# A change to a kernel

A Trainium2 kernel in raw Bass. Each change is traced through the code before it is run; then its result is given, and at the end why.

## The inputs

From the reference program:

~~~python
kernel_name = 'mk_prb_d1_jaxref_r8_1b6516'
~~~

The reference program's inputs, by name, type and shape:

~~~text
L0_attn_hidden_states: float32 [8, 256, 256]
L0_attn_W_in: float32 [256, 8512]
L0_attn_conv_w: float32 [4352, 4]
L0_attn_conv_b: float32 [4352]
L0_attn_A: float32 [64]
L0_attn_D: float32 [64]
L0_attn_dt_bias: float32 [64]
L0_attn_norm_w: float32 [4096]
L0_attn_W_out: float32 [4096, 256]
L0_ffn_W1: float32 [6, 1024, 256]
L0_ffn_B1: float32 [6, 1024]
L0_ffn_W2: float32 [6, 256, 1024]
L0_ffn_B2: float32 [6, 256]
L0_ffn_LN_G: float32 [5, 256]
L0_ffn_LN_B: float32 [5, 256]
~~~

## The kernel

This version passes the check below. Parts that the changes do not touch are left out, as marked.

~~~python
from collections import namedtuple
from contextlib import ExitStack
import concourse.bass as bass
from concourse import mybir
F32 = mybir.dt.float32
F32R = mybir.dt.float32r
ALU = mybir.AluOpType
ACT = mybir.ActivationFunctionType
P = 128
SEQ = 256
NSEQ = 8
TOK = NSEQ * SEQ
TILES = TOK // P
DM = 256
KD = DM // P
DI = 4096
NCT = DI // P
PAIRS = NCT // 2
# ... lines 19 to 22 left out
BLK = 512
NB = TOK // BLK
TPB = BLK // P
SPB = BLK // SEQ
# ... lines 27 to 34 left out
def build(nc, hidden, w_bcdt, conv_bc, dt_par, w_xz, conv_par, d_par, w_out,
          w1, w2, b2, ln_g, ln_b, ln_cols, ident_in, mask_in, out):
    cs_dram = nc.dram_tensor("cs_rows", [NH, TOK], F32, kind="Internal").ap()
    xn_dram = nc.dram_tensor("xn_rows", [TOK, DM], F32, kind="Internal").ap()
    tiled = lambda ap: ap.rearrange("(t p) d -> p t d", p=P)
    with ExitStack() as ctx:
        def sb(name, shape, dt=F32, stack=ctx):
            return stack.enter_context(nc.sbuf_tensor(name, shape, dt))
        ident = sb("ident", [P, P])
        xhi = sb("xhi", [P, KD, TOK], F32R)
        xlo = sb("xlo", [P, KD, TOK], F32R)
        acc = sb("acc", [P, TILES, DM])
# ... lines 47 to 49 left out
        with ExitStack() as mixer:
# ... lines 51 to 57 left out
            srow = sb("srow", [P, 2, HPT, TOK // 2], stack=mixer)
            srow_in = [mixer.enter_context(nc.semaphore(f"srow_in{i}")) for i in range(2)]
            xt = sb("xt", [P, 2, TOK], stack=mixer)
            zt = sb("zt", [P, 2, TOK], stack=mixer)
            stages = Stages(*[mixer.enter_context(nc.semaphore(name)) for name in Stages._fields])
            tokpar = sb("tokpar", [P, TILES, NH], stack=mixer)
            prepare(nc, hidden, xn_dram, w_bcdt, conv_bc, dt_par, mask_in, cs_dram, ident_in, ident,
                    xhi, xlo, acc, gmat, tokpar, w_xz, wraw, whi, wlo, w_in,
                    conv_par, conv, conv_in, srow, srow_in, xt, zt, stages, tiled)
            mix(nc, w_xz, conv_par, d_par, w_out, w1, cs_dram, ident, xhi, xlo, acc, gmat, tokpar,
                wraw, whi, wlo, w_in, conv, conv_in, srow, srow_in, xt, zt, stages,
# ... lines 69 to 71 left out
def prepare(nc, hidden, xn_dram, w_bcdt, conv_bc, dt_par, mask_in, cs_dram, ident_in, ident,
            xhi, xlo, acc, gmat, tokpar, w_xz, wraw, whi, wlo, w_in,
            conv_par, conv, conv_in, srow, srow_in, xt, zt, stages, tiled):
    with ExitStack() as ctx:
        sb = lambda name, shape, dt=F32: ctx.enter_context(nc.sbuf_tensor("prep_" + name, shape, dt))
        sem = lambda name: ctx.enter_context(nc.semaphore("prep_" + name))
        hid = sb("hid", [P, TILES, DM])
# ... lines 79 to 85 left out
        par = sb("par", [P, 2])
        bc_hi = sb("bc_hi", [P, KD, 3 * P], F32R)
        bc_lo = sb("bc_lo", [P, KD, 3 * P], F32R)
        bct = sb("bct", [P, 2, TOK])
        v = sb("v", [P, TOK])
        u = sb("u", [P, TOK])
        w = sb("w", [P, TOK])
        dtcs = sb("dtcs", [P, TOK])
# ... lines 94 to 97 left out
        bank = [ctx.enter_context(nc.psum_tensor(f"prep_bank{i}", [P, BLK], F32)) for i in range(8)]
# ... lines 99 to 143 left out
        def _(sp):
# ... lines 145 to 151 left out
            for dst, src in ((par, dt_par), (cbc, conv_bc), (mask, mask_in)):
                sp.dma_start(dst[:], src).then_inc(consts_in, 16)
# ... lines 154 to 167 left out
        def _(pool):
# ... lines 169 to 171 left out
            for b in range(NB):
# ... lines 173 to 175 left out
                if b == 1:
                    pool.wait_ge(bc_hi_done, 1)
                    pool.tensor_tensor(bc_lo[:], bc_raw, bc_hi[:].bitcast(F32),
                                       ALU.subtract).then_inc(bc_split, 1)
            for c in range(2):
                pool.wait_ge(w_hi_done, c + 1)
                pool.tensor_tensor(wlo[:, c].rearrange("p k m -> p (k m)"), wraw[:, c],
                                   whi[:, c].rearrange("p k m -> p (k m)").bitcast(F32),
                                   ALU.subtract).then_inc(w_lo_done, 1)
            pool.memset(ones[:], 1.0).then_inc(ones_set, 1)
            pool.memset(acc[:], 0.0).then_inc(ones_set, 1)
            for b in range(NB):
                c = slice(b * BLK, (b + 1) * BLK)
                pool.wait_ge(ln_done, b + 1)
                pool.tensor_tensor(u[:, c], w[:, c], u[:, c], ALU.subtract).then_inc(log_done, 1)
# ... lines 191 to 200 left out
        def _(pe):
# ... lines 202 to 231 left out
            def g(s):
# ... lines 233 to 235 left out
                dst = bank[4 + s % 2]
                o = s * SEQ
                pe.matmul(dst[:, 0:SEQ], bct[:, 0, o:o + P], bct[:, 1, o:o + SEQ],
                          start=True, stop=True)
                pe.matmul(dst[:, SEQ:LW], bct[:, 0, o + P:o + SEQ], bct[:, 1, o + P:o + SEQ],
# ... lines 241 to 265 left out
        def _(act):
            def conv0(n):
                m, b = n // NB, n % NB
                act.wait_ge(proj_done, NB + n + 1)
                act.activation(bct[:, m, b * BLK:(b + 1) * BLK], bank[(NB + n) % 8][:], ACT.Identity,
                               bias=cbc[:, m, TAPS:TAPS + 1],
                               scale=cbc[:, m, TAPS - 1:TAPS]).then_inc(conv0_done, 1)
            for b in range(NB):
                if b == 1:
                    act.wait_ge(bc_in, 16)
                    act.copy(bc_hi[:], bc_raw).then_inc(bc_hi_done, 1)
                for k in range(KD):
                    act.wait_ge(xt_done, KD * b + k + 1)
                    act.copy(xhi[:, k, b * BLK:(b + 1) * BLK], tp[b % 2][k][:]).then_inc(hi_done, 1)
            for c in range(2):
                act.wait_ge(w_in[c], 16)
                act.copy(whi[:, c].rearrange("p k m -> p (k m)"), wraw[:, c]).then_inc(w_hi_done, 1)
            act.wait_ge(consts_in, 48)
            act.wait_ge(tiny_set, 1)
            for b in range(NB):
                c = slice(b * BLK, (b + 1) * BLK)
                act.wait_ge(proj_done, b + 1)
                act.activation(u[:, c], bank[b][:], ACT.Abs, bias=par[:, 0:1]).then_inc(abs_done, 1)
                act.activation(v[:, c], bank[b][:], ACT.Relu, bias=par[:, 0:1]).then_inc(v_done, 1)
            for b in range(NB):
                c = slice(b * BLK, (b + 1) * BLK)
# ... lines 292 to 295 left out
            for b in range(NB):
                c = slice(b * BLK, (b + 1) * BLK)
# ... lines 298 to 301 left out
            for n in range(2 * NB):
                m, b = n // NB, n % NB
                if n == NB:
                    act.wait_ge(conv_in[0], 16)
                    for k in range(NB):
                        act.wait_ge(stages.px_done, k + 1)
                        act.activation(xt[:, 0, k * BLK:(k + 1) * BLK], bank[(6, 7, 0, 1)[k]][:],
                                       ACT.Identity, bias=conv[:, 0, TAPS:TAPS + 1],
                                       scale=conv[:, 0, TAPS - 1:TAPS]).then_inc(stages.conv0_done, 1)
                act.wait_ge(conv_done, n + 1)
                c = bct[:, m, b * BLK:(b + 1) * BLK]
                act.activation(c, c, ACT.Silu).then_inc(bct_done, 1)
            for b in range(NB):
                c = slice(b * BLK, (b + 1) * BLK)
# ... lines 316 to 319 left out
            for b in range(NB):
                act.wait_ge(tr_done, b + 1)
                act.copy(tokraw[:, b * TPB:(b + 1) * TPB, :],
                         bank[2 + b % 2][:].rearrange("p (t h) -> p t h", t=TPB)
                         ).then_inc(tr_copied, 1)
            for b in range(NB):
                act.wait_ge(stages.conv_done, b + 1)
                x = xt[:, 0, b * BLK:(b + 1) * BLK]
                act.activation(x, x, ACT.Silu).then_inc(stages.x_done, 1)
            for b in range(NB):
                act.wait_ge(stages.pz_done, b + 1)
                act.activation(zt[:, 0, b * BLK:(b + 1) * BLK], bank[(6, 7, 0, 1)[b]][:],
                               ACT.Silu).then_inc(stages.z_done, 1)
        @block.vector
        def _(dve):
            def lo_part(b):
                for k in range(KD):
                    dve.wait_ge(hi_done, KD * b + k + 1)
                    dve.tensor_tensor(xlo[:, k, b * BLK:(b + 1) * BLK], tp[b % 2][k][:],
                                      xhi[:, k, b * BLK:(b + 1) * BLK].bitcast(F32),
                                      ALU.subtract).then_inc(lo_done, 1)
# ... lines 341 to 350 left out
            def taps(pair):
                for k in range(1, TAPS):
                    for i in range(2):
                        n = 2 * pair + i
# ... lines 355 to 357 left out
                        else:
                            dve.wait_ge(tap_done, 4 * pair + 2 * (k - 2) + i + 1)
                        conv_tap(dve, bct[:, m, b * BLK:(b + 1) * BLK], bank[(NB + n) % 8][:],
                                 cbc[:, m, TAPS - 1 - k:TAPS - k], k
                                 ).then_inc(tap_done if k < TAPS - 1 else conv_done, 1)
            def decays(b):
                c = slice(b * BLK, (b + 1) * BLK)
                dve.wait_ge(softplus_done, b + 1)
                dve.tensor_scalar(v[HD:P, c], u[HD:P, c], par[HD:P, 1:2], -1.0, ALU.mult,
# ... lines 367 to 374 left out
            def first_taps(pair):
                done = [stages.conv0_done, stages.tap1_done, stages.tap2_done, stages.conv_done]
                for k in range(1, TAPS):
                    for b in (2 * pair, 2 * pair + 1):
                        dve.wait_ge(done[k - 1], b + 1)
                        conv_tap(dve, xt[:, 0, b * BLK:(b + 1) * BLK], bank[(6, 7, 0, 1)[b]][:],
# ... lines 381 to 386 left out
            for b in range(NB):
# ... lines 388 to 390 left out
                for t in range(b * TPB, (b + 1) * TPB):
                    dve.tensor_scalar(hid[:, t, :], hid[:, t, :], mv[:, t, 0:1], rstd[:, t:t + 1],
                                      ALU.subtract, ALU.mult).then_inc(xn_done, 1)
# ... lines 394 to 396 left out
            for b in range(NB):
                c = slice(b * BLK, (b + 1) * BLK)
                dve.wait_ge(u_done, b + 1)
                dve.tensor_scalar(w[:, c], u[:, c], 1.0, None, ALU.add).then_inc(w_done, 1)
            for b in range(NB):
                c = slice(b * BLK, (b + 1) * BLK)
                dve.wait_ge(w_done, b + 1)
                dve.scalar_tensor_tensor(u[:, c], w[:, c], -1.0, u[:, c], ALU.add,
                                         ALU.subtract).then_inc(lost_done, 1)
# ... lines 406 to 417 left out
            masked_g(3)
            first_taps(1)
            for s in range(4, NSEQ):
                masked_g(s)
def project(pe, dst, w_hi, w_lo, xhi, xlo, b):
    cols = slice(b * BLK, (b + 1) * BLK)
    passes = [(w, x, k) for k in range(KD) for w, x in ((w_hi, xhi), (w_hi, xlo), (w_lo, xhi))]
    for i, (w, x, k) in enumerate(passes):
        last = pe.matmul(dst, w[:, k, :], x[:, k, cols], start=(i == 0), stop=(i == len(passes) - 1))
    return last
def load_rows(sp, cs_dram, srow, srow_in, c, half):
    for h in range(HPT):
        sp.dma_start(srow[:, half, h, :],
                     cs_dram[bass.ds(HPT * c + h, 1), half * TOK // 2:(half + 1) * TOK // 2]
                     .partition_broadcast(P)).then_inc(srow_in[half], 16)
def conv_tap(dve, dst, src, weight, k):
    d = dst.rearrange("p (s t) -> p s t", t=SEQ)
    s = src.rearrange("p (s t) -> p s t", t=SEQ)
    return dve.scalar_tensor_tensor(d[:, :, k:SEQ], s[:, :, 0:SEQ - k], weight, d[:, :, k:SEQ],
                                    ALU.mult, ALU.add)
def wait_past(eng, sem, count):
    if not (isinstance(count, int) and count <= 0):
        eng.wait_ge(sem, count)
Tile = namedtuple('Tile', 'c par pair')
def mix(nc, w_xz, conv_par, d_par, w_out, w1, cs_dram, ident, xhi, xlo, acc, gmat, tokpar,
        wraw, whi, wlo, w_in, conv, conv_in, srow, srow_in, xt, zt, stages, w1raw, w1_in, meansq):
    DVE_G = [(0, 0)]
    POOL_G = [(b, s) for b in range(NB) for s in range(SPB) if (b, s) not in DVE_G]
    with ExitStack() as ctx:
        sb = lambda name, shape, dt=F32: ctx.enter_context(nc.sbuf_tensor("mix_" + name, shape, dt))
        ps = lambda name: ctx.enter_context(nc.psum_tensor("mix_" + name, [P, BLK], F32))
        sem = lambda name: ctx.enter_context(nc.semaphore("mix_" + name))
# ... lines 450 to 464 stand in the diff
        py = [ps(f"py{i}") for i in range(2)]
        po = [ps(f"po{i}") for i in range(2)]
        d_in = [sem(f"d_in{i}") for i in range(2)]
        o_in = sem("o_in")
        px_done, pz_done, conv0_done, tap1_done, tap2_done, conv_done, x_done, z_done = stages
        w_hi_done = sem("w_hi_done")
# ... lines 471 to 478 stand in the diff
        dec_done = sem("dec_done")
        dve_g_done = sem("dve_g_done")
        pool_g_done = sem("pool_g_done")
# ... lines 482 to 490 stand in the diff
        pool_set = sem("pool_set")
        ms_done = sem("ms_done")
# ... lines 493 to 503 stand in the diff
                    now, old = Tile(2 * q + e, e, q), Tile(2 * q + e - 1, 1 - e, q + e - 1)
                    new, next_new = Tile(2 * q + e + 1, 1 - e, q + e), Tile(2 * q + e + 2, e, q + 1)
                    step(q, e, now, old, new, next_new, first, last)
            pairs(eng, body)
        first_tile, last_tile = Tile(0, 0, 0), Tile(NCT - 1, 1, PAIRS - 1)
        def cols(b):
            return slice(b * BLK, (b + 1) * BLK)
        @block.sync
        def _(sp):
            def load(c, src, dst, sem):
                sp.dma_start(dst, src[bass.ds(c, 1)].rearrange("o p n -> (o p) n")).then_inc(sem, 16)
# ... lines 515 to 521 stand in the diff
                    c = 2 * q + e
                    ahead = not (last and e)
                    if not last:
                        wait_past(sp, w_split, c - 1)
                        load(c + 2, w_xz, wraw[:, e], w_in[e])
                        sp.wait_ge(conv_done, NB * (c + 1))
                        load(c + 2, conv_par, conv[:, e], conv_in[e])
                    if ahead:
                        wait_past(sp, yd_done, NB * c)
                        load(c + 1, d_par, dcol[:, 1 - e], d_in[1 - e])
                        for half in range(2):
                            sp.wait_ge(arg_done, SPB * (NB * c + NB // 2 * (half + 1)))
                            load_rows(sp, cs_dram, srow, srow_in, c + 1, half)
            pairs(sp, body)
        @block.gpsimd
        def _(pool):
            pool.memset(sqacc[:], 0.0).then_inc(pool_set, 1)
            pool.memset(onesq[:], 1.0).then_inc(pool_set, 1)
            pool.wait_ge(pool_set, 2)
            def w_lo(t):
                pool.wait_ge(w_hi_done, t.c - 1)
# ... lines 543 to 562 stand in the diff
                wait_past(pool, sq_added, n - NB + 1)
                pool.tensor_tensor(sqacc[:, cols(b)], sqacc[:, cols(b)], sq[:, b % 2, :],
                                   ALU.add).then_inc(sq_added, 1)
            def step(q, e, now, old, new, next_new, first, last):
                before = not (first and e == 0)
                times_g(now, 0, 1)
                if before:
                    add_square(old, 0)
                times_g(now, 1, 0)
                times_g(now, 1, 1)
                if before:
# ... lines 574 to 599 stand in the diff
        def _(pe):
            def project_x(t, b):
                if b == 0:
                    wait_past(pe, w_split, t.c - 1)
                if b >= 2:
                    pe.wait_ge(conv_done, NB * t.c + b - 1)
                else:
                    wait_past(pe, z_done, NB * t.c + b - 1)
                project(pe, pa[b % 2][:], whi[:, t.par, 0:KD], wlo[:, t.par, 0:KD], xhi, xlo,
                        b).then_inc(px_done, 1)
            def project_z(t, b):
                if b >= 2:
                    pe.wait_ge(z_done, NB * t.c + b - 1)
                else:
                    pe.wait_ge(conv_done, NB * t.c + b + 3)
                project(pe, pa[b % 2][:], whi[:, t.par, KD:], wlo[:, t.par, KD:], xhi, xlo,
                        b).then_inc(pz_done, 1)
            def tokens(t, b):
                n = NB * t.c + b
                pe.wait_ge(x_done, n + 1)
                wait_past(pe, xtok_copied, n - 1)
                for k in range(b * TPB, (b + 1) * TPB):
                    last = pe.transpose(pt[b % 2][:, k % TPB * P:(k % TPB + 1) * P],
                                        xt[:, t.par, k * P:(k + 1) * P], ident[:])
                last.then_inc(xtok_done, 1)
            def outputs(t, b, s):
                n = NB * t.c + b
                if s == 0:
                    pe.wait_ge(xtok_copied, n + 1)
                    wait_past(pe, gated, n - 1)
                if (b, s) in POOL_G:
                    pe.wait_ge(pool_g_done, len(POOL_G) * t.c + POOL_G.index((b, s)) + 1)
                else:
                    pe.wait_ge(dve_g_done, len(DVE_G) * t.c + DVE_G.index((b, s)) + 1)
                o = s * SEQ
                for j, i, m in ((0, slice(o, o + SEQ), slice(0, SEQ)),
                                (1, slice(o + P, o + SEQ), slice(SEQ, LW))):
                    for h in range(HPT):
                        hp = slice(h * HD, (h + 1) * HD)
                        last = pe.matmul(py[b % 2][hp, i], xtok[:, b % 2, 2 * s + j, hp],
                                         dec[:, b % 2, s, h, m], start=(j == 0), stop=(j == 1))
# ... lines 641 to 656 stand in the diff
                if ahead:
                    project_x(new, 0)
                    project_x(new, 1)
                tokens(now, 0)
                tokens(now, 1)
                if e == 1 and not first:
                    output_rows(q - 1, 2, 0)
                    output_rows(q - 1, 2, 1)
                if e == 0 and not first:
                    output_rows(q - 1, 0, 0)
                    output_rows(q - 1, 0, 1)
                tokens(now, 2)
                outputs(now, 0, 0)
                outputs(now, 0, 1)
                if ahead:
                    project_x(new, 2)
                    project_x(new, 3)
                outputs(now, 1, 0)
                tokens(now, 3)
                outputs(now, 1, 1)
                if e == 1 and not first:
                    output_rows(q - 1, 3, 0)
                    output_rows(q - 1, 3, 1)
                if e == 0 and not first:
                    output_rows(q - 1, 1, 0)
                    output_rows(q - 1, 1, 1)
                outputs(now, 2, 0)
                outputs(now, 2, 1)
                if ahead:
                    project_z(new, 0)
                    project_z(new, 1)
                    project_z(new, 2)
# ... lines 689 to 692 left out
            for b in range(NB):
                output_rows(PAIRS - 1, b, 0)
                output_rows(PAIRS - 1, b, 1)
            pe.wait_ge(sq_added, NB * NCT)
            for t in range(TILES):
                last = pe.matmul(pt[0][:, t:t + 1], sqacc[:, t * P:(t + 1) * P], onesq[:, 0:1],
                                 start=True, stop=True)
            last.then_inc(ms_done, 1)
        @block.scalar
        def _(act):
            def w_hi(t):
                act.wait_ge(w_in[t.par], 16 * (t.pair + 1))
                wait_past(act, pz_done, NB * (t.c - 1))
                act.copy(whi[:, t.par].rearrange("p k m -> p (k m)"), wraw[:, t.par]
                         ).then_inc(w_hi_done, 1)
            def conv0(t, b):
                n = NB * t.c + b
                if b == 0:
                    act.wait_ge(conv_in[t.par], 16 * (t.pair + 1))
                act.wait_ge(px_done, n + 1)
                wait_past(act, yd_done, n - 2 * NB + 1)
                act.activation(xt[:, t.par, cols(b)], pa[b % 2][:], ACT.Identity,
                               bias=conv[:, t.par, TAPS:TAPS + 1],
                               scale=conv[:, t.par, TAPS - 1:TAPS]).then_inc(conv0_done, 1)
            def silu_x(t, b):
                act.wait_ge(conv_done, NB * t.c + b + 1)
                act.activation(xt[:, t.par, cols(b)], xt[:, t.par, cols(b)],
                               ACT.Silu).then_inc(x_done, 1)
            def silu_z(t, b):
                act.wait_ge(pz_done, NB * t.c + b + 1)
                wait_past(act, gated, NB * (t.c - 2) + b + 1)
                act.activation(zt[:, t.par, cols(b)], pa[b % 2][:], ACT.Silu).then_inc(z_done, 1)
            def decays(t, b, s):
# ... lines 726 to 740 stand in the diff
                wait_past(act, y_done, SPB * (n - 1))
                act.copy(xtok[:, b % 2].rearrange("p t c -> p (t c)"), pt[b % 2][:]
# ... lines 743 to 755 stand in the diff
                decays(now, 0, 0)
                decays(now, 0, 1)
                if ahead:
                    conv0(new, 0)
                    conv0(new, 1)
                if before:
                    square(old, 0)
                copy_tokens(now, 0)
                decays(now, 1, 0)
                if before:
                    square(old, 1)
                decays(now, 1, 1)
# ... lines 768 to 778 stand in the diff
                    conv0(new, 3)
                if before:
                    square(old, 2)
                copy_tokens(now, 2)
                copy_tokens(now, 3)
                decays(now, 3, 0)
                decays(now, 3, 1)
                if ahead:
                    silu_x(new, 0)
# ... lines 788 to 814 stand in the diff
            def tap(t, b, k):
                before, done = [(conv0_done, tap1_done), (tap1_done, tap2_done),
                                (tap2_done, conv_done)][k - 1]
                dve.wait_ge(before, NB * t.c + b + 1)
                conv_tap(dve, xt[:, t.par, cols(b)], pa[b % 2][:],
                         conv[:, t.par, TAPS - 1 - k:TAPS - k], k).then_inc(done, 1)
            def s_by_tokens(t):
                wait_past(dve, arg_done, SPB * NB * (t.c - 1))
                dve.tensor_copy(stok[:, t.par], tokpar[:, :, bass.ds(HPT * t.c, HPT)]
                                ).then_inc(stok_done, 1)
            def exponents(t, b, s):
                m = SPB * (NB * t.c + b) + s
                half, i0 = b // 2, b % 2 * BLK + s * SEQ
                if b == 0 and s == 0:
                    dve.wait_ge(stok_done, t.c + 1)
                if b % 2 == 0 and s == 0:
                    dve.wait_ge(srow_in[half], 16 * HPT * (t.c + 1))
                wait_past(dve, y_done, m - 2 * SPB + 1)
                for h in range(HPT):
                    for j, i, k in ((0, slice(i0, i0 + SEQ), slice(0, SEQ)),
                                    (1, slice(i0 + P, i0 + SEQ), slice(SEQ, LW))):
                        tile = b * TPB + 2 * s + j
                        last = dve.tensor_scalar(dec[:, b % 2, s, h, k], srow[:, half, h, i],
                                                 stok[:, t.par, tile, h:h + 1], -CAP,
                                                 ALU.subtract, ALU.max)
                last.then_inc(arg_done, 1)
            def times_g(t, b, s):
                dve.wait_ge(dec_done, SPB * (NB * t.c + b) + s + 1)
                d = dec[:, b % 2, s]
                g = gmat[:, b * SPB + s, :].unsqueeze(1).broadcast_to([P, HPT, LW])
                dve.tensor_tensor(d, d, g, ALU.mult).then_inc(dve_g_done, 1)
            def add_dx(t, b):
                n = NB * t.c + b
                if b == 0:
                    dve.wait_ge(d_in[t.par], 16 * (t.pair + 1))
                dve.wait_ge(y_done, SPB * (n + 1))
                dve.scalar_tensor_tensor(py[b % 2][:], xt[:, t.par, cols(b)], dcol[:, t.par],
                                         py[b % 2][:], ALU.mult, ALU.add).then_inc(yd_done, 1)
            def gate(t, b):
# ... lines 854 to 867 stand in the diff
            exponents(first_tile, 0, 0)
            exponents(first_tile, 0, 1)
            exponents(first_tile, 1, 0)
            def step(q, e, now, old, new, next_new, first, last):
                before = not (first and e == 0)
                ahead = not (last and e == 1)
                exponents(now, 1, 1)
                if before:
                    add_dx(old, 3)
                times_g(now, 0, 0)
                if before:
                    gate(old, 3)
                if ahead:
                    tap(new, 0, 1)
                    tap(new, 1, 1)
                    tap(new, 0, 2)
                    tap(new, 1, 2)
                    tap(new, 0, 3)
                    tap(new, 1, 3)
                exponents(now, 2, 0)
                add_dx(now, 0)
                exponents(now, 2, 1)
                gate(now, 0)
                if e == 1 and not first:
                    add_rows(q - 1, 2, 0)
                    add_rows(q - 1, 2, 1)
                if e == 0 and not first:
                    add_rows(q - 1, 0, 0)
                    add_rows(q - 1, 0, 1)
                exponents(now, 3, 0)
                if ahead:
                    tap(new, 2, 1)
# ... lines 900 to 925 left out
            add_dx(last_tile, 3)
            gate(last_tile, 3)
            for b in range(NB):
                add_rows(PAIRS - 1, b, 0)
                add_rows(PAIRS - 1, b, 1)
# ... lines 931 to 933 left out
def mlp(nc, hidden, xn_dram, w1, w2, b2, ln_g, ln_b, ln_cols, ident, xhi, xlo, acc, out,
        w1raw, w1_in, meansq, tiled):
    with ExitStack() as ctx:
        sb = lambda name, shape, dt=F32: ctx.enter_context(nc.sbuf_tensor("mlp_" + name, shape, dt))
        ps = lambda name: ctx.enter_context(nc.psum_tensor("mlp_" + name, [P, BLK], F32))
        sem = lambda name: ctx.enter_context(nc.semaphore("mlp_" + name))
        res = sb("res", [P, TILES, DM])
        w1hi = sb("w1hi", [P, KD, HID], F32R)
        w1lo = sb("w1lo", [P, KD, HID], F32R)
        w2raw = sb("w2raw", [P, KH, DM])
        w2hi = sb("w2hi", [P, KH, DM], F32R)
        w2lo = sb("w2lo", [P, KH, DM], F32R)
        b1c = sb("b1c", [P, KH])
        gbc = sb("gbc", [P, (NL - 1) * 2 * KD])
        grow = sb("grow", [P, 3, DM])
        h = sb("h", [P, 4, BLK])
        hhi = sb("hhi", [P, KH, BLK], F32R)
        hlo = sb("hlo", [P, KH, BLK], F32R)
        u = sb("u2", [P, 2, TPB, DM])
        xf = sb("xf", [P, KD, BLK])
# ... lines 954 to 958 left out
        hidt = sb("hidt", [P, TPB, DM])
# ... lines 960 to 1001 left out
        def layers(eng, body):
            body(0, True, False)
            with eng.Fori(1, NL - 1) as l:
                body(l, False, False)
            body(NL - 1, False, True)
        @block.sync
        def _(sp):
# ... lines 1009 to 1012 left out
            def body(l, first, last):
                if last:
                    return
                sp.wait_ge(w2_split, KH * l + KH)
                sp.dma_start(w1raw[:], w1[bass.ds(l + 1, 1)].rearrange("o p n -> (o p) n")
                             ).then_inc(w1_in, 16)
                if first:
                    sp.wait_ge(res_done, NB)
                else:
                    sp.wait_ge(res_done, NB * l + NB)
                for i, row in enumerate((ln_g[bass.ds(l, 1), :], ln_b[bass.ds(l, 1), :],
                                         b2[bass.ds(l + 1, 1), :])):
                    sp.dma_start(grow[:, i, :], row.partition_broadcast(P)).then_inc(grow_in, 16)
                sp.dma_start(w2raw[:], w2[bass.ds(l + 1, 1)].rearrange("o p k m -> (o p) k m")
                             ).then_inc(w2_in, 16)
            layers(sp, body)
# ... lines 1029 to 1038 left out
        def _(pool):
            def w1_lo(l, j):
                pool.wait_ge(w1_hi_done, KH * l + j + 1)
                hj = slice(j * P, (j + 1) * P)
                pool.tensor_tensor(w1lo[:, :, hj], w1tiles[:, :, hj], w1hi[:, :, hj].bitcast(F32),
                                   ALU.subtract).then_inc(w1_split, 1)
            def w2_lo(l, j):
                pool.wait_ge(w2_hi_done, KH * l + j + 1)
                pool.tensor_tensor(w2lo[:, j, :], w2raw[:, j, :], w2hi[:, j, :].bitcast(F32),
                                   ALU.subtract).then_inc(w2_split, 1)
# ... lines 1049 to 1052 left out
            def residual(l, b):
                n = NB * l + b
                r = res[:, b * TPB:(b + 1) * TPB, :]
                rows = lambda i: grow[:, i, :].unsqueeze(1).broadcast_to([P, TPB, DM])
# ... lines 1057 to 1070 left out
            for b in range(NB):
                r = res[:, b * TPB:(b + 1) * TPB, :]
                pool.tensor_tensor(r, r, grow[:, 2, :].unsqueeze(1).broadcast_to([P, TPB, DM]),
                                   ALU.add).then_inc(res_done, 1)
            def body(l, first, last):
                if not first:
                    inverse_deviation(l - 1, NB - 1)
                    residual(l - 1, NB - 1)
                if last:
                    pool.wait_ge(rms_scaled, TILES)
                    for b in range(NB):
                        a = acc[:, b * TPB:(b + 1) * TPB, :]
                        pool.wait_ge(hid_in, 16 * (b + 1))
                        pool.tensor_tensor(a, a, hidt[:], ALU.add).then_inc(mixed, 1)
                        pool.wait_ge(mixed, b + 1)
                        pool.tensor_tensor(a, a, res[:, b * TPB:(b + 1) * TPB, :],
                                           ALU.add).then_inc(all_added, 1)
                    return
                pool.wait_ge(grow_in, 48 * l + 64)
                pool.tensor_tensor(grow[:, 1, :], grow[:, 1, :], grow[:, 2, :],
                                   ALU.add).then_inc(brow_done, 1)
                pool.wait_ge(brow_done, 1 * l + 1)
                for b in range(1, NB):
                    inverse_deviation(l, b - 1)
                    residual(l, b - 1)
                    for j in range(KH):
                        if b == 2:
                            w1_lo(l + 1, j)
                        if b == 3:
                            w2_lo(l + 1, j)
            layers(pool, body)
        @block.tensor
        def _(pe):
# ... lines 1104 to 1124 left out
            def second_product(l, b, j, first):
# ... lines 1126 to 1129 left out
                for t in range(TPB):
                    if j == 0 and not (first and b == 0):
                        pe.wait_ge(u_done, TPB * (n - 1) + t + 1)
                    dst = p2[t][:, 0:DM]
                    k = slice(t * P, (t + 1) * P)
                    pe.matmul(dst, hhi[:, j, k], w2hi[:, j, :], start=(j == 0), stop=False)
                    pe.matmul(dst, hhi[:, j, k], w2lo[:, j, :], start=False, stop=False)
                    last = pe.matmul(dst, hlo[:, j, k], w2hi[:, j, :], start=False,
# ... lines 1138 to 1141 left out
            def body(l, first, last):
                for b in range(NB):
                    for j in range(KH):
                        second_product(l, b, j, first)
                        if b < NB - 1:
                            first_product(l, b + 1, j, first)
                        elif not last:
                            first_product(l + 1, 0, j, False)
                        if j == 3:
                            if b == 0:
                                if not first:
                                    transposes(l - 1, NB - 1, False)
                            elif not last:
                                transposes(l, b - 1, first)
            layers(pe, body)
        @block.scalar
        def _(act):
            def hidden_tile(l, b, j, first):
# ... lines 1160 to 1169 left out
                act.copy(hhi[:, j, :], h[:, j % 4, :]).then_inc(hhi_done, 1)
            def x_hi(l, b):
                n = NB * l + b
                for k in range(KD):
                    act.wait_ge(xf_done, KD * n + k + 1)
                    act.copy(xhi[:, k, b * BLK:(b + 1) * BLK], xf[:, k, :]).then_inc(xhi_done, 1)
            def w1_hi(l, j):
                hj = slice(j * P, (j + 1) * P)
                act.copy(w1hi[:, :, hj], w1tiles[:, :, hj]).then_inc(w1_hi_done, 1)
            def w2_hi(l, j):
                act.copy(w2hi[:, j, :], w2raw[:, j, :]).then_inc(w2_hi_done, 1)
            def biases(l):
                act.copy(b1c[:], w1raw[:, KD * HID:]).then_inc(b1_done, 1)
# ... lines 1183 to 1191 left out
            def body(l, first, last):
                if first:
                    act.wait_ge(rms_done, 1)
                for b in range(NB):
                    if b == 2 and not last:
                        act.wait_ge(w1_in, 16 * (l + 2))
                    if b == 3 and not last:
                        act.wait_ge(w2_in, 16 * (l + 2))
                        act.wait_ge(gelu_done, KH * NB * (l + 1))
                        biases(l + 1)
                    for j in range(KH):
                        if b < NB - 1:
                            hidden_tile(l, b + 1, j, first)
                        elif not last:
                            hidden_tile(l + 1, 0, j, False)
                        if b == 2 and not last:
                            w1_hi(l + 1, j)
                        if b == 3 and not last:
                            act.wait_ge(second_done, KH * (NB * l + b) + j + 1)
                            w2_hi(l + 1, j)
                        if first and j >= KH - TPB:
                            t = b * TPB + j - (KH - TPB)
                            act.activation(acc[:, t, :], acc[:, t, :], ACT.Identity,
                                           scale=rms[:, t:t + 1]).then_inc(rms_scaled, 1)
                        if j == 3:
                            if b == 0:
                                if not first:
                                    x_hi(l - 1, NB - 1)
                            elif not last:
                                x_hi(l, b - 1)
            layers(act, body)
        @block.vector
        def _(dve):
            def h_lo(l, b, j):
                dve.wait_ge(hhi_done, KH * (NB * l + b) + j + 1)
                dve.tensor_tensor(hlo[:, j, :], h[:, j % 4, :], hhi[:, j, :].bitcast(F32),
                                  ALU.subtract).then_inc(hlo_done, 1)
            def sums(l, b, first):
# ... lines 1230 to 1235 left out
                for t in range(TPB):
                    dve.tensor_tensor(u[:, b % 2, t, :], p2[t][:, 0:DM], res[:, b * TPB + t, :],
# ... lines 1238 to 1249 left out
            def normalised(l, b):
                dve.wait_ge(rstd_done, NB * l + b + 1)
                for t in range(TPB):
                    dve.tensor_scalar(u[:, b % 2, t, :], u[:, b % 2, t, :], mv[:, t, 0:1],
                                      rstd[:, t:t + 1], ALU.subtract, ALU.mult).then_inc(norm_done, 1)
# ... lines 1255 to 1264 left out
            def x_lo(l, b):
                n = NB * l + b
                for k in range(KD):
                    dve.wait_ge(xhi_done, KD * n + k + 1)
                    dve.tensor_tensor(xlo[:, k, b * BLK:(b + 1) * BLK], xf[:, k, :],
                                      xhi[:, k, b * BLK:(b + 1) * BLK].bitcast(F32),
                                      ALU.subtract).then_inc(xlo_done, 1)
            def last_sums(b):
# ... lines 1273 to 1275 left out
                for t in range(TPB):
                    a = acc[:, b * TPB + t, :]
                    dve.tensor_tensor(a, p2[t][:, 0:DM], a, ALU.add).then_inc(u_done, 1)
# ... lines 1279 to 1281 left out
            def body(l, first, last):
                for b in range(NB):
                    before = None
                    if b == 0 and not first:
                        before = (l - 1, NB - 1)
                    elif b > 0 and not last:
                        before = (l, b - 1)
                    if before:
                        sums(*before, first)
                    elif last:
                        last_sums(b - 1)
                    h_lo(l, b, KH - 1)
                    if before:
                        variances(*before)
                    for j in range(KH - 1):
                        if b < NB - 1:
                            h_lo(l, b + 1, j)
                        elif not last:
                            h_lo(l + 1, 0, j)
                        if before and j == 0:
                            normalised(*before)
                        if before and j == 3:
                            x_full(*before, first)
                        if before and j == 4:
                            x_lo(*before)
            layers(dve, body)
            last_sums(NB - 1)
def kernel(**inputs):
# ... lines 1310 to 1313 left out
    def cols(x, n):
        return np.moveaxis(x.reshape(n, P, *x.shape[1:]), 0, 1)
    w_in = cols(a["L0_attn_W_in"], KD)
# ... lines 1317 to 1326 left out
    arrays = dict(
        hidden=a["L0_attn_hidden_states"].reshape(TOK, DM),
# ... lines 1329 to 1335 left out
        .reshape(NCT // 2, 2, P, DM + 1).transpose(0, 2, 1, 3),
        w1=np.concatenate([w1.reshape(NL, P, KD * HID), b1], axis=2),
        w2=a["L0_ffn_W2"].transpose(0, 2, 1).reshape(NL, KH, P, DM).transpose(0, 2, 1, 3),
# ... lines 1339 to 1350 left out
    result = nc.dram_tensor("result", (TOK, DM), F32, kind="ExternalOutput").ap()
# ... lines 1352 to 1354 left out
~~~

## The check

Each version is built for the chip and then run in the instruction-level simulator with its race detector on. The run must end, and the outputs must be finite and agree with the reference within bounds. A version can fail by a data race, a semaphore race, a deadlock, NaN or inf, wrong values, a read of memory that it has not written, or a refusal by the build. The simulator fills memory that was never written with NaN and refuses most reads of bytes that still belong to an earlier tile.

## Change 1, to the kernel above

~~~diff
--- before.py
+++ after.py
@@ -450,15 +450,12 @@
         dcol = sb("dcol", [P, 2, 1])
         stok = sb("stok", [P, 2, TILES, HPT])
         oraw = sb("oraw", [P, 2, DM + 1])
-        ohi = sb("ohi", [P, 2, DM], F32R)
-        olo = sb("olo", [P, 2, DM], F32R)
+        osc = sb("osc", [P, 2, DM])
         xtok = sb("xtok", [P, 2, TPB, P])
         dec = sb("dec", [P, 2, SPB, HPT, LW])
-        yg = sb("yg", [P, NB, BLK])
+        yg = sb("yg", [P, 2, 2, TOK])
         sq = sb("sq", [P, 2, BLK])
         sqacc = sb("sqacc", [P, TOK])
-        ghi = sb("ghi", [P, 2, TOK], F32R)
-        glo = sb("glo", [P, 2, TOK], F32R)
         onesq = sb("onesq", [P, 2])
         pa = [ps(f"pa{i}") for i in range(2)]
         pt = [ps(f"pt{i}") for i in range(2)]
@@ -471,8 +468,6 @@
         w_split = sem("w_split")
         stok_done = sem("stok_done")
         o_scaled = sem("o_scaled")
-        o_hi_done = sem("o_hi_done")
-        o_split = sem("o_split")
         xtok_done = sem("xtok_done")
         xtok_copied = sem("xtok_copied")
         arg_done = sem("arg_done")
@@ -482,9 +477,7 @@
         y_done = sem("y_done")
         yd_done = sem("yd_done")
         gated = sem("gated")
-        ghi_done = sem("ghi_done")
         sq_done = sem("sq_done")
-        glo_done = sem("glo_done")
         sq_added = sem("sq_added")
         o_done = sem("o_done")
         o_added = sem("o_added")
@@ -493,11 +486,8 @@
         ms_copied = sem("ms_copied")
         block = ctx.enter_context(nc.Block())
         def pairs(eng, body):
-            body(0, True, False)
-            body(1, False, False)
-            with eng.Fori(2, PAIRS - 1) as q:
-                body(q, False, False)
-            body(PAIRS - 1, False, True)
+            for q in range(PAIRS):
+                body(q, q == 0, q == PAIRS - 1)
         def steps(eng, step):
             def body(q, first, last):
                 for e in range(2):
@@ -515,7 +505,7 @@
             load(0, d_par, dcol[:, 0], d_in[0])
             sp.dma_start(w1raw[:], w1[0]).then_inc(w1_in, 16)
             def body(q, first, last):
-                wait_past(sp, o_split, 1 * q)
+                wait_past(sp, o_scaled, 2 * q)
                 sp.dma_start(oraw[:], w_out[bass.ds(q, 1)].rearrange("o p e n -> (o p) e n")
                              ).then_inc(o_in, 16)
                 for e in range(2):
@@ -543,20 +533,11 @@
                 pool.tensor_tensor(wlo[:, t.par].rearrange("p k m -> p (k m)"), wraw[:, t.par],
                                    whi[:, t.par].rearrange("p k m -> p (k m)").bitcast(F32),
                                    ALU.subtract).then_inc(w_split, 1)
-            def o_lo(q):
-                pool.wait_ge(o_hi_done, 1 * q + 1)
-                pool.tensor_tensor(olo[:], oraw[:, :, 0:DM], ohi[:].bitcast(F32),
-                                   ALU.subtract).then_inc(o_split, 1)
             def times_g(t, b, s):
                 pool.wait_ge(dec_done, SPB * (NB * t.c + b) + s + 1)
                 d = dec[:, b % 2, s]
                 g = gmat[:, b * SPB + s, :].unsqueeze(1).broadcast_to([P, HPT, LW])
                 pool.tensor_tensor(d, d, g, ALU.mult).then_inc(pool_g_done, 1)
-            def low(t, b):
-                pool.wait_ge(ghi_done, NB * t.c + b + 1)
-                pool.tensor_tensor(glo[:, t.par, cols(b)], yg[:, b, :],
-                                   ghi[:, t.par, cols(b)].bitcast(F32),
-                                   ALU.subtract).then_inc(glo_done, 1)
             def add_square(t, b):
                 n = NB * t.c + b
                 pool.wait_ge(sq_done, n + 1)
@@ -574,26 +555,16 @@
                     add_square(old, 1)
                 times_g(now, 2, 0)
                 times_g(now, 2, 1)
-                if before:
-                    low(old, 2)
                 times_g(now, 3, 0)
                 if not last:
                     w_lo(next_new)
                 times_g(now, 3, 1)
-                if before:
-                    low(old, 3)
-                if e == 1:
-                    o_lo(q)
-                low(now, 0)
-                low(now, 1)
                 if before:
                     add_square(old, 2)
                     add_square(old, 3)
             steps(pool, step)
             add_square(last_tile, 0)
             add_square(last_tile, 1)
-            low(last_tile, 2)
-            low(last_tile, 3)
             add_square(last_tile, 2)
             add_square(last_tile, 3)
         @block.tensor
@@ -641,16 +612,15 @@
                 last.then_inc(y_done, 1)
             def output_rows(q, b, i):
                 if i == 0:
-                    pe.wait_ge(glo_done, NB * (2 * q + 1) + b + 1)
-                    pe.wait_ge(o_split, q + 1)
+                    pe.wait_ge(gated, NB * (2 * q + 1) + b + 1)
+                    pe.wait_ge(o_scaled, 2 * q + 2)
                 wait_past(pe, o_added, 2 * NB * q + 2 * b + i - 1)
                 for t in (2 * i, 2 * i + 1):
                     dst = po[i][:, (t % 2) * DM:(t % 2 + 1) * DM]
                     k = slice((b * TPB + t) * P, (b * TPB + t + 1) * P)
                     for e in range(2):
-                        pe.matmul(dst, ghi[:, e, k], ohi[:, e, :], start=(e == 0), stop=False)
-                        pe.matmul(dst, ghi[:, e, k], olo[:, e, :], start=False, stop=False)
-                        last = pe.matmul(dst, glo[:, e, k], ohi[:, e, :], start=False, stop=(e == 1))
+                        last = pe.matmul(dst, yg[:, q % 2, e, k], osc[:, e, :], start=(e == 0),
+                                         stop=(e == 1))
                 last.then_inc(o_done, 1)
             def step(q, e, now, old, new, next_new, first, last):
                 ahead = not (last and e == 1)
@@ -726,15 +696,11 @@
                 act.wait_ge(arg_done, SPB * (NB * t.c + b) + s + 1)
                 d = dec[:, b % 2, s].rearrange("p h i -> p (h i)")
                 act.activation(d, d, ACT.Exp, scale=-1.0).then_inc(dec_done, 1)
-            def high(t, b):
-                act.wait_ge(gated, NB * t.c + b + 1)
-                wait_past(act, o_done, 2 * NB * (t.pair - 1) + 2 * (b + 1))
-                act.copy(ghi[:, t.par, cols(b)], yg[:, b, :]).then_inc(ghi_done, 1)
             def square(t, b):
                 n = NB * t.c + b
                 act.wait_ge(gated, n + 1)
                 wait_past(act, sq_added, n - 1)
-                act.activation(sq[:, b % 2, :], yg[:, b, :], ACT.Square).then_inc(sq_done, 1)
+                act.activation(sq[:, b % 2, :], yg[:, t.pair % 2, t.par, cols(b)], ACT.Square).then_inc(sq_done, 1)
             def copy_tokens(t, b):
                 n = NB * t.c + b
                 act.wait_ge(xtok_done, n + 1)
@@ -743,13 +709,10 @@
                          ).then_inc(xtok_copied, 1)
             def scale_o(q):
                 act.wait_ge(o_in, 16 * (q + 1))
+                wait_past(act, o_done, 2 * NB * q)
                 for e in range(2):
-                    act.activation(oraw[:, e, 0:DM], oraw[:, e, 0:DM], ACT.Identity,
+                    act.activation(osc[:, e, :], oraw[:, e, 0:DM], ACT.Identity,
                                    scale=oraw[:, e, DM:DM + 1]).then_inc(o_scaled, 1)
-            def o_hi(q):
-                wait_past(act, o_done, 2 * NB * q)
-                act.wait_ge(o_scaled, 2 * q + 2)
-                act.copy(ohi[:], oraw[:, :, 0:DM]).then_inc(o_hi_done, 1)
             def step(q, e, now, old, new, next_new, first, last):
                 before = not (first and e == 0)
                 ahead = not (last and e == 1)
@@ -768,11 +731,7 @@
                 if not last:
                     w_hi(next_new)
                 copy_tokens(now, 1)
-                if e == 0:
-                    scale_o(q)
                 decays(now, 2, 0)
-                if before:
-                    high(old, 2)
                 decays(now, 2, 1)
                 if ahead:
                     conv0(new, 2)
@@ -788,27 +747,22 @@
                     silu_x(new, 1)
                     silu_x(new, 2)
                 if before:
-                    high(old, 3)
                     square(old, 3)
                 if ahead:
                     silu_z(new, 0)
                 if e == 1:
-                    o_hi(q)
+                    scale_o(q)
                 if ahead:
                     silu_z(new, 1)
-                high(now, 0)
                 if ahead:
                     silu_x(new, 3)
-                high(now, 1)
                 if ahead:
                     silu_z(new, 2)
                     silu_z(new, 3)
             steps(act, step)
             square(last_tile, 0)
             square(last_tile, 1)
-            high(last_tile, 2)
             square(last_tile, 2)
-            high(last_tile, 3)
             square(last_tile, 3)
         @block.vector
         def _(dve):
@@ -854,14 +808,14 @@
                 n = NB * t.c + b
                 dve.wait_ge(yd_done, n + 1)
                 dve.wait_ge(z_done, n + 1)
-                wait_past(dve, sq_done, n - NB + 1)
-                wait_past(dve, glo_done, n - NB + 1)
-                dve.tensor_tensor(yg[:, b, :], py[b % 2][:], zt[:, t.par, cols(b)],
+                wait_past(dve, sq_done, n - 4 * NB + 1)
+                wait_past(dve, o_done, 2 * NB * (t.pair - 2) + 2 * (b + 1))
+                dve.tensor_tensor(yg[:, t.pair % 2, t.par, cols(b)], py[b % 2][:], zt[:, t.par, cols(b)],
                                   ALU.mult).then_inc(gated, 1)
             def add_rows(q, b, i):
                 m = 2 * NB * q + 2 * b + i
                 dve.wait_ge(o_done, m + 1)
-                wait_past(dve, o_added, m - 2 * NB + 1 if isinstance(m, int) else m - 1)
+                wait_past(dve, o_added, m - 2 * NB + 1)
                 rows = acc[:, b * TPB + 2 * i:b * TPB + 2 * i + 2, :].rearrange("p t d -> p (t d)")
                 dve.tensor_tensor(rows, po[i][:], rows, ALU.add).then_inc(o_added, 1)
             s_by_tokens(first_tile)
~~~

### Trace

1. Hunks in order.
   - Allocation: `ohi`, `olo`, `ghi` and `glo` go. `osc` [P,2,256] F32 arrives. `yg` grows from [P,4,512] to [P,2,2,2048].
   - Semaphores `o_hi_done`, `o_split`, `ghi_done` and `glo_done` go.
   - `pairs`: the `Fori` over q = 2..14 becomes a Python loop over q = 0..15.
   - SP: the `oraw` load waits on `o_scaled` >= 2q.
   - Pool: `o_lo` and `low` go.
   - PE `output_rows`: waits on `gated` and `o_scaled`, with two F32 matmuls per destination instead of six F32R ones.
   - ACT: `high` and `o_hi` go; `square` reads the new `yg`; `scale_o` writes `osc`, waits on `o_done`, and moves to e == 1.
   - DVE: `gate` has new waits and a new destination; `add_rows` loses its dynamic branch.

2. Space per partition. Removed: `ohi` and `olo` 2 KiB each, `ghi` and `glo` 16 KiB each, 36 KiB in all. Added: `osc` 2 KiB, and `yg` grows from 8 to 32 KiB, 26 KiB in all. Usage falls by 10 KiB. PSUM is unchanged.

3. Do all expressions survive q as an int? `yg[:, q % 2, e, k]` needs an int, and `for q in range(PAIRS)` supplies one. `Tile.pair`: old has q+e-1. At e=0 the old tile 2q-1 is in pair q-1; at e=1 the old tile 2q is in pair q. New has q+e, so tile 2q+2 is in pair q+1. All agree with c // 2. The uses `bass.ds(c, 1)` and `bass.ds(HPT * t.c, HPT)` already took ints in the former `body(0, ...)`. `wait_past` skips ints at or below 0, which only means that there is no earlier user in `mix` to wait for. The unrolled counts end where the former last static body ended.

4. Operand legality. `pe.matmul(dst, yg[:, q % 2, e, k], osc[:, e, :], ...)`: stationary is [128,128] F32 and moving is [128,256] F32, both in SBUF. The destination is 256 columns of a 512-column bank. The kernel already multiplies F32 by F32 in `outputs`. Precision is no worse in form: the three-term split product is replaced by a direct F32 product.

   Accumulation: for t = 2i the group is e=0 with start, then e=1 with stop. Then t = 2i+1 starts in the other half of the same bank. The Trainium skill's PSUM page says a first-flag matmul clears bits, not data, over the whole bank, and that two groups open at once are the danger. Here the first group is finished before the second starts, so its sums stay.

5. Does PE read `yg` only once it is written? `output_rows(q, b, 0)` waits `gated >= NB*(2q+1)+b+1`. `gate` runs on DVE in order n = 4c+b: `gate(old, 3)`, then `gate(now, 0)` and so on. For q=0, b=0 the count is 5: tile 0 blocks 0..3 and tile 1 block 0. Both e halves of block 0 are in. For b=3 the count is 8. For q=15, b=3 it is 4*31+4 = 128, the total. The wait is under `i == 0`; i=1 follows on the same queue with the same b, so it is covered.

6. Can `gate` overwrite `yg` while someone reads it? The slot `[pair % 2, par, b]` was last written four tiles before, at n-16. The readers are `square` and `output_rows`.
   - `square`: `sq_done >= n-4*NB+1` = n-15, which includes square n-16. Squares run in n order: old 0, 1, 2, 3 in each step.
   - PE: `o_done >= 2*NB*(t.pair-2)+2*(b+1)`. Each pair gives eight increments in the order b0, b1 (e=0), b2, b3 (e=1). For pair 2, b=0 the count is 2: both row groups of pair 0, block 0. For pair 2, b=3 it is 8. For pair 15, b=3 it is 112, all of pairs 0..13.

   The increment is on the last matmul of a call, and the skill's TensorE page says that matmuls complete in program order. Both readers are therefore held off.

7. `osc` has one buffer. Is it rewritten too soon? `scale_o(q)` waits `o_done >= 8q`: all eight calls for each of pairs 0..q-1. PE waits `o_scaled >= 2q+2`, both halves of pair q. Because `scale_o(q+1)` needs `o_done` 8(q+1), `osc` still holds pair q while PE reads it. `oraw`: SP reloads after `o_scaled >= 2q`, when both activations that read it, scale column included, have finished. ACT waits `o_in >= 16*(q+1)`, and only one such DMA is in flight at a time.

8. Does the later `scale_o` close a cycle? In step (q, e=1) ACT waits for `o_done` 8q, which is PE's `output_rows(q-1, 3, 1)` in the same step, after `outputs(now, 1, 1)`. What PE needs from ACT before that:
   - `decays(now, 1, 1)`, `copy_tokens(now, 0)` and `copy_tokens(now, 1)`, all earlier in ACT's step;
   - for `project_x(new, 2)` and `project_x(new, 3)`, `conv_done` for blocks 0 and 1, hence `conv0(new, 0)` and `conv0(new, 1)`, also earlier;
   - for `tokens(now, 3)`, `xtok_copied >= 4c+2`, met by the copies of blocks 0 and 1.

   `output_rows(q-1, 3, 1)` also needs `o_added` 8(q-1)+6, which is `add_rows(q-1, 2, 1)`, placed after DVE's `gate(now, 0)`. That gate needs `y_done` of block 0 and `z_done` of the current tile, from the step before. No link leads back to `scale_o(q)`. The removed `o_hi` held the same wait in the same place.

9. SP: body(q) stalls until `scale_o(q-1)` in ACT step (q-1, e=1). Could ACT need a load from body(q) before that? Its `w_hi(next_new)` takes tile 2q+1, loaded in body(q-1) at e=1. Its `conv0(new, ...)` takes tile 2q, loaded in body(q-1) at e=0. `dcol` and `srow` for tile 2q also come from body(q-1). `scale_o(q)` needs the first load of body(q), a whole pair later. No cycle appears.

10. DVE: could `gate`'s wait on `o_done` stall? At pair q it asks for at most 8(q-1), which PE produces in pair q-1's e=1 step. `gate(old, 3)` at (q, e=0) has pair q-1 and asks for 8(q-2). PE meets both without needing the gate that waits.

11. `add_rows`: `o_added >= m-7` covers addition m-8, the last writer of the same `acc` rows. m = 8 needs 1; m = 127 needs 120. The preceding seven additions touch other rows, so looser than m-1 is enough. `po` reuse is held by PE's `o_added >= m-1`.

12. Removed blocks: did another buffer lean on `low`, `high` or `o_lo`? `py` reuse waits on `gated` n-1, `zt` on `gated` of tile c-2, `sq` on `sq_added` n-1, `sqacc` on `sq_added` n-3, `wlo` and `whi` through `w_hi_done` and `pz_done`, and `dec` on `y_done`. None of these waits goes through `low`, `high` or `o_lo`. In the printed lines no wait on a deleted semaphore remains. Lines 689-692 and 900-925 are left out and lie outside the diff.

13. Weighing: no fault was found. The riskiest new access is `gate`'s write into a `yg` slot that PE read a pair earlier, closed by `wait_past(dve, o_done, 2 * NB * (t.pair - 2) + 2 * (b + 1))`. Next is the single `osc`, closed by `wait_past(act, o_done, 2 * NB * q)`. The forecast is that the version passes.

Verdict before the run: it passes the check (chance of passing: 90 in 100).

### Result

The version passed the check. It also gave the right result on a Trainium2 chip.

## Why change 1 passed

A near version deadlocked:

~~~text
DeadlockException: Deadlock detected!
simulate(): machine quiescent with 25 timeline(s) still parked — deadlock:
  Core 0: DVE waits for PE, PE waits for DVE.
  The program has branches, so an instruction said to be still to come may never run.
  Core 0: DVE is stuck at I-3540 (TensorTensor, kernel.py:816): mix_o_done (Sem178) is 5 and must be >= 6. PE I-1697 (Matmult, kernel.py:625) would add 1, but comes 3 instructions after I-1694, where PE is stuck; 26 more instructions would add to it.
  Core 0: PE is stuck at I-1694 (Matmult, kernel.py:625): mix
~~~

From that version to this one (the hunks that bear on the fault; 2 others are left out):

~~~diff
--- before.py
+++ after.py
@@ -454,5 +454,5 @@
         xtok = sb("xtok", [P, 2, TPB, P])
         dec = sb("dec", [P, 2, SPB, HPT, LW])
-        yg = sb("yg", [P, 2, TOK])
+        yg = sb("yg", [P, 2, 2, TOK])
         sq = sb("sq", [P, 2, BLK])
         sqacc = sb("sqacc", [P, TOK])
@@ -487,9 +487,6 @@
         block = ctx.enter_context(nc.Block())
         def pairs(eng, body):
-            body(0, True, False)
-            body(1, False, False)
-            with eng.Fori(2, PAIRS - 1) as q:
-                body(q, False, False)
-            body(PAIRS - 1, False, True)
+            for q in range(PAIRS):
+                body(q, q == 0, q == PAIRS - 1)
         def steps(eng, step):
             def body(q, first, last):
@@ -812,12 +809,12 @@
                 dve.wait_ge(yd_done, n + 1)
                 dve.wait_ge(z_done, n + 1)
-                wait_past(dve, sq_done, n - 2 * NB + 1)
-                wait_past(dve, o_done, 2 * NB * (t.pair - 1) + 2 * (b + 1))
-                dve.tensor_tensor(yg[:, t.par, cols(b)], py[b % 2][:], zt[:, t.par, cols(b)],
+                wait_past(dve, sq_done, n - 4 * NB + 1)
+                wait_past(dve, o_done, 2 * NB * (t.pair - 2) + 2 * (b + 1))
+                dve.tensor_tensor(yg[:, t.pair % 2, t.par, cols(b)], py[b % 2][:], zt[:, t.par, cols(b)],
                                   ALU.mult).then_inc(gated, 1)
             def add_rows(q, b, i):
                 m = 2 * NB * q + 2 * b + i
                 dve.wait_ge(o_done, m + 1)
-                wait_past(dve, o_added, m - 2 * NB + 1 if isinstance(m, int) else m - 1)
+                wait_past(dve, o_added, m - 2 * NB + 1)
                 rows = acc[:, b * TPB + 2 * i:b * TPB + 2 * i + 2, :].rearrange("p t d -> p (t d)")
                 dve.tensor_tensor(rows, po[i][:], rows, ALU.add).then_inc(o_added, 1)
~~~

The easiest place to break was DVE's `gate`, which may write a `yg` slot only after PE has read it. In this version `yg` has two pair slots, and the wait is `wait_past(dve, o_done, 2 * NB * (t.pair - 2) + 2 * (b + 1))`. For pair 1, block 2 the count is 8*(-1)+6 = -2, so there is no wait. For pair 2, block 2 it is 6, which PE reaches a pair earlier, in step (1, e=1).

The near version had one pair slot and `t.pair - 1`, so pair 1, block 2 needed `o_done` 6. Its message says exactly that: DVE I-3540 has `mix_o_done` 5 and needs 6. Line 816 is the `gate` write.

The sixth increment is `output_rows(0, 2, 1)`, whose four matmuls begin at I-1694. Their only printed wait is `wait_past(pe, o_added, ...)`, here 4, met by `add_rows(0, 1, 1)` on DVE. The message is cut before it names the semaphore, and that `add_rows` call lies in left-out lines, so its place behind the stuck `gate` is likely.

The tile is likely 2: in tile 3's step `add_rows(q - 1, 2, 1)`, which also needs `o_done` 6, stands in the printed part ahead of any `gate(now, 2)`. The rule, from code and message: a queue's wait must not need another queue's work that itself waits on something later in the first queue. Unrolling lets `q % 2` and `t.pair % 2` be plain ints.

The trace in hindsight. Step 10 decided it, with step 6: recounted, pair q asks for at most 8(q-2)+8 = 8(q-1), whose last call is `output_rows(q-2, 3, 1)` in step (q-1, e=1), and `gate(old, 3)` asks for 8(q-3)+8 = 8(q-2). Step 10 was brief for the place where the near version failed. It did not follow PE's `o_added` wait back to DVE, and the `add_rows(q - 1, 1, ...)` calls are in left-out lines. The result settles that doubt, and with it the freedom from cycles in steps 8 and 9, for this order of instructions. The chip run confirms the values there.

To carry over. When a buffer's reuse wait points at work that another queue does later, count the pairs between writer and reader, and follow that reader's own waits back to the writer's queue; one more slot must come with a wait moved by the same distance.
